# Pacing of the indirect row gathers on the GpSimd queue

A Trainium2 kernel in raw Bass, reviewed for correctness before it was run.

## The reference

~~~python
import numpy as np
import jax
import jax.numpy as jnp
def _softmax(x, axis=-1):
    return jax.nn.softmax(x, axis=axis)
def _gelu(x):
    return jax.nn.gelu(x, approximate=True)
def _silu(x):
    return jax.nn.silu(x)
def _sigmoid(x):
    return jax.nn.sigmoid(x)
def _layernorm(x, axis=-1, eps=1e-05):
    m = jnp.mean(x, axis=axis, keepdims=True)
    v = jnp.var(x, axis=axis, keepdims=True)
    return (x - m) / jnp.sqrt(v + eps)
def _scatter_add(tgt, idx, src, axis=0):
    return tgt.at[idx].add(src)
def _segment_sum(src, seg, n):
    return jax.ops.segment_sum(src, seg, n)
kernel_name = 'mk_gnn_resnorm_d4_gnn_r64_58393f'
def setup_inputs(seed: int=0):
    np.random.seed(seed)
    _w = jnp.asarray
    def _rec_inputs():
        import jax
        import jax.numpy as jnp
        _gk = jax.random.key(seed)
        x = -0.0005121 + 1.001 * jax.random.normal(jax.random.fold_in(_gk, 1), (100000, 64), jnp.float32)
        src = jax.random.randint(jax.random.fold_in(_gk, 2), (25000,), 0, 100000, jnp.int32)
        dst = jnp.minimum((100000 * jax.random.uniform(jax.random.fold_in(_gk, 3), (25000,)) ** 2.0).astype(jnp.int32), 99999)
        _o = jnp.argsort(dst, stable=True)
        src = src[_o]
        dst = dst[_o]
        edge_attr_64 = 4.59472e-05 + 1.00006 * jax.random.normal(jax.random.fold_in(_gk, 12), (25000, 64), jnp.float32)
        return (x, src, dst, edge_attr_64)
    x, src, dst, edge_attr_64 = _rec_inputs()
    def _L0_gnn_setup():
        import jax, jax.numpy as jnp
        import numpy as np
        N_NODES = 50000
        N_EDGES = 12500
        HID = 64
        ALPHA = 0.5
        EPS = 0.1
        key = jax.random.key(seed)
        k1, k2, k3, k4 = jax.random.split(key, 4)
        h = jax.random.normal(k1, (N_NODES, HID), dtype=jnp.float32)
        gate_w = jax.random.normal(k2, (2 * HID, 1), dtype=jnp.float32) * 0.05
        gate_b = jnp.zeros((1,), dtype=jnp.float32)
        src = jax.random.randint(k3, (N_EDGES,), 0, N_NODES, dtype=jnp.int64 if jax.config.jax_enable_x64 else jnp.int32)
        dst = jax.random.randint(k4, (N_EDGES,), 0, N_NODES, dtype=jnp.int64 if jax.config.jax_enable_x64 else jnp.int32)
        return {'h': h, 'gate_w': gate_w, 'gate_b': gate_b, 'src': src, 'dst': dst}
    _L0_gnn_all = _L0_gnn_setup()
    _L0_gnn_in = {k: v for k, v in _L0_gnn_all.items() if k in ('gate_w', 'gate_b')}
    del _L0_gnn_all
    def _L1_gnn_setup():
        import jax, jax.numpy as jnp
        import numpy as np
        N_NODES = 50000
        N_EDGES = 12500
        def gat_layer(x, src, dst, W, a_s, a_d, b, concat):
            N = x.shape[0]
            H, C = a_s.shape
            h = (x @ W).reshape(N, H, C)
            alpha_s = jnp.einsum('nhc,hc->nh', h, a_s)
            alpha_d = jnp.einsum('nhc,hc->nh', h, a_d)
            logits = jax.nn.leaky_relu(alpha_s[src] + alpha_d[dst], 0.2)
            m = jax.ops.segment_max(logits, dst, num_segments=N)
            e = jnp.exp(logits - m[dst])
            s = jax.ops.segment_sum(e, dst, num_segments=N)
            a = e / s[dst]
            out = jax.ops.segment_sum(h[src] * a[:, :, None], dst, num_segments=N)
            out = out.reshape(N, H * C) if concat else out.mean(axis=1)
            return out + b
        key = jax.random.key(seed)
        ks = jax.random.split(key, 10)
        in_c, hid, heads, out_c = (64, 64, 2, 64)
        x = jax.random.normal(ks[0], (N_NODES, in_c), dtype=jnp.float32)
        edge_index = jax.random.randint(ks[1], (2, N_EDGES), 0, N_NODES, dtype=jnp.int64)
        sc = lambda f: 1.0 / np.sqrt(f)
        W1 = jax.random.normal(ks[2], (in_c, heads * hid), dtype=jnp.float32) * sc(in_c)
        as1 = jax.random.normal(ks[3], (heads, hid), dtype=jnp.float32) * sc(hid)
        ad1 = jax.random.normal(ks[4], (heads, hid), dtype=jnp.float32) * sc(hid)
        b1 = jnp.zeros((heads * hid,), dtype=jnp.float32)
        W2 = jax.random.normal(ks[5], (heads * hid, heads * out_c), dtype=jnp.float32) * sc(heads * hid)
        as2 = jax.random.normal(ks[6], (heads, out_c), dtype=jnp.float32) * sc(out_c)
        ad2 = jax.random.normal(ks[7], (heads, out_c), dtype=jnp.float32) * sc(out_c)
        b2 = jnp.zeros((out_c,), dtype=jnp.float32)
        return {'x': x, 'edge_index': edge_index, 'W1': W1, 'as1': as1, 'ad1': ad1, 'b1': b1, 'W2': W2, 'as2': as2, 'ad2': ad2, 'b2': b2}
    _L1_gnn_all = _L1_gnn_setup()
    _L1_gnn_in = {k: v for k, v in _L1_gnn_all.items() if k in ('W1', 'as1', 'ad1', 'b1', 'W2', 'as2', 'ad2', 'b2')}
    del _L1_gnn_all
    def _L2_gnn_setup():
        import jax, jax.numpy as jnp
        import numpy as np
        N_NODES = 50000
        N_EDGES = 12500
        FEAT_DIM = 64
        key = jax.random.key(seed)
        k1, k2, k3 = jax.random.split(key, 3)
        x = jax.random.normal(k1, (N_NODES, FEAT_DIM), dtype=jnp.float32)
        beta = jnp.ones((1,), dtype=jnp.float32)
        row_index = jnp.sort(jax.random.randint(k2, (N_EDGES,), 0, N_NODES, dtype=jnp.int32))
        col_index = jax.random.randint(k3, (N_EDGES,), 0, N_NODES, dtype=jnp.int32)
        return {'x': x, 'beta': beta, 'row_index': row_index, 'col_index': col_index}
    _L2_gnn_all = _L2_gnn_setup()
    _L2_gnn_in = {k: v for k, v in _L2_gnn_all.items() if k in ('beta',)}
    del _L2_gnn_all
    def _L3_gnn_setup():
        import jax, jax.numpy as jnp
        import numpy as np
        N_NODES = 100000
        N_EDGES = 1250000
        D = 64
        key = jax.random.key(seed)
        ks = jax.random.split(key, 8)
        x = jax.random.normal(ks[0], (N_NODES, D), dtype=jnp.float32)
        edge_index = jax.random.randint(ks[1], (2, N_EDGES), 0, N_NODES, dtype=jnp.int64)
        edge_attr = jax.random.normal(ks[2], (N_EDGES, D), dtype=jnp.float32)
        s = 1.0 / np.sqrt(D)
        Wl = jax.random.uniform(ks[3], (D, D), jnp.float32, -s, s)
        bl = jax.random.uniform(ks[4], (D,), jnp.float32, -s, s)
        Wn = jax.random.uniform(ks[5], (D, D), jnp.float32, -s, s)
        bn = jax.random.uniform(ks[6], (D,), jnp.float32, -s, s)
        return {'x': x, 'edge_index': edge_index, 'edge_attr': edge_attr, 'Wl': Wl, 'bl': bl, 'Wn': Wn, 'bn': bn}
    _L3_gnn_all = _L3_gnn_setup()
    _L3_gnn_in = {k: v for k, v in _L3_gnn_all.items() if k in ('Wl', 'bl', 'Wn', 'bn')}
    del _L3_gnn_all
    return {'x': x, 'src': src, 'dst': dst, 'edge_attr_64': edge_attr_64, 'L0_gnn_gate_w': _L0_gnn_in['gate_w'], 'L0_gnn_gate_b': _L0_gnn_in['gate_b'], 'L1_gnn_W1': _L1_gnn_in['W1'], 'L1_gnn_as1': _L1_gnn_in['as1'], 'L1_gnn_ad1': _L1_gnn_in['ad1'], 'L1_gnn_b1': _L1_gnn_in['b1'], 'L1_gnn_W2': _L1_gnn_in['W2'], 'L1_gnn_as2': _L1_gnn_in['as2'], 'L1_gnn_ad2': _L1_gnn_in['ad2'], 'L1_gnn_b2': _L1_gnn_in['b2'], 'L2_gnn_beta': _L2_gnn_in['beta'], 'L3_gnn_Wl': _L3_gnn_in['Wl'], 'L3_gnn_bl': _L3_gnn_in['bl'], 'L3_gnn_Wn': _L3_gnn_in['Wn'], 'L3_gnn_bn': _L3_gnn_in['bn']}
def reference(x, src, dst, edge_attr_64, L0_gnn_gate_w, L0_gnn_gate_b, L1_gnn_W1, L1_gnn_as1, L1_gnn_ad1, L1_gnn_b1, L1_gnn_W2, L1_gnn_as2, L1_gnn_ad2, L1_gnn_b2, L2_gnn_beta, L3_gnn_Wl, L3_gnn_bl, L3_gnn_Wn, L3_gnn_bn):
    import jax
    import jax.numpy as jnp
    def _L0_gnn_ref(h, gate_w, gate_b, src, dst):
        import jax, jax.numpy as jnp
        import numpy as np
        N_NODES = 50000
        N_EDGES = 12500
        HID = 64
        ALPHA = 0.5
        EPS = 0.1
        n_nodes = h.shape[0]
        n_edges = src.shape[0]
        deg = jax.ops.segment_sum(jnp.ones((n_edges,), h.dtype), dst, num_segments=n_nodes)
        norm = jnp.clip(deg, 1.0, None) ** (-0.5)
        b_node = jnp.zeros((n_nodes,), h.dtype)
        w_dst = gate_w[:h.shape[1], 0]
        w_src = gate_w[h.shape[1]:, 0]
        g = jnp.tanh(h[dst] @ w_dst + h[src] @ w_src + gate_b[0])
        e = g * (norm[dst] * norm[src] * ALPHA + (EPS - ALPHA) * b_node[dst] * b_node[src])
        z = jax.ops.segment_sum(h[src] * e[:, None], dst, num_segments=n_nodes)
        return z
    def _L1_gnn_ref(x, edge_index, W1, as1, ad1, b1, W2, as2, ad2, b2):
        import jax, jax.numpy as jnp
        import numpy as np
        N_NODES = 50000
        N_EDGES = 12500
        def gat_layer(x, src, dst, W, a_s, a_d, b, concat):
            N = x.shape[0]
            H, C = a_s.shape
            h = (x @ W).reshape(N, H, C)
            alpha_s = jnp.einsum('nhc,hc->nh', h, a_s)
            alpha_d = jnp.einsum('nhc,hc->nh', h, a_d)
            logits = jax.nn.leaky_relu(alpha_s[src] + alpha_d[dst], 0.2)
            m = jax.ops.segment_max(logits, dst, num_segments=N)
            e = jnp.exp(logits - m[dst])
            s = jax.ops.segment_sum(e, dst, num_segments=N)
            a = e / s[dst]
            out = jax.ops.segment_sum(h[src] * a[:, :, None], dst, num_segments=N)
            out = out.reshape(N, H * C) if concat else out.mean(axis=1)
            return out + b
        N = x.shape[0]
        loops = jnp.arange(N, dtype=edge_index.dtype)
        src = jnp.concatenate([edge_index[0], loops])
        dst = jnp.concatenate([edge_index[1], loops])
        h = gat_layer(x, src, dst, W1, as1, ad1, b1, concat=True)
        out = gat_layer(h, src, dst, W2, as2, ad2, b2, concat=False)
        return out
    def _L2_gnn_ref(x, beta, row_index, col_index):
        import jax, jax.numpy as jnp
        import numpy as np
        N_NODES = 50000
        N_EDGES = 12500
        FEAT_DIM = 64
        N = x.shape[0]
        eps = 1e-08
        xn = x * jax.lax.rsqrt(jnp.sum(x * x, axis=-1, keepdims=True) + eps)
        att = beta[0] * jnp.sum(xn[row_index] * xn[col_index], axis=-1)
        m = jax.ops.segment_max(att, row_index, num_segments=N)
        m = jnp.where(jnp.isfinite(m), m, 0.0)
        e = jnp.exp(att - m[row_index])
        denom = jax.ops.segment_sum(e, row_index, num_segments=N)
        alpha = e / jnp.maximum(denom[row_index], 1e-16)
        out = jax.ops.segment_sum(alpha[:, None] * x[col_index], row_index, num_segments=N)
        return out
    def _L3_gnn_ref(x, edge_index, edge_attr, Wl, bl, Wn, bn):
        import jax, jax.numpy as jnp
        import numpy as np
        N_NODES = 100000
        N_EDGES = 1250000
        D = 64
        src = edge_index[0]
        dst = edge_index[1]
        e_proj = edge_attr @ Wl + bl
        msg = jax.nn.relu(x[src] + e_proj)
        agg = jax.ops.segment_sum(msg, dst, num_segments=x.shape[0])
        return (x + agg) @ Wn + bn
    edge_index = jnp.stack([src, dst])
    x = _layernorm(x + _L0_gnn_ref(x, L0_gnn_gate_w, L0_gnn_gate_b, src, dst), axis=-1)
    x = _layernorm(x + _L1_gnn_ref(x, edge_index, L1_gnn_W1, L1_gnn_as1, L1_gnn_ad1, L1_gnn_b1, L1_gnn_W2, L1_gnn_as2, L1_gnn_ad2, L1_gnn_b2), axis=-1)
    x = _layernorm(x + _L2_gnn_ref(x, L2_gnn_beta, src, dst), axis=-1)
    x = _layernorm(x + _L3_gnn_ref(x, edge_index, edge_attr_64, L3_gnn_Wl, L3_gnn_bl, L3_gnn_Wn, L3_gnn_bn), axis=-1)
    return x
_drawn_inputs = setup_inputs
def setup_inputs(seed=0):
    import zlib
    import numpy as np
    out = dict(_drawn_inputs(seed))
    spreads = {'L1_gnn_b1': (0.0, 0.1), 'L1_gnn_b2': (0.0, 0.1)}
    factors = {'L1_gnn_ad1': 3.495, 'L1_gnn_ad2': 11.552, 'L3_gnn_bl': 5.354}
    for name, (base, spread) in spreads.items():
        noise = np.random.default_rng([zlib.crc32(name.encode()), seed]).standard_normal(out[name].shape)
        drawn = base * np.exp(spread * noise) if base else spread * noise
        out[name] = jnp.asarray(drawn.astype(out[name].dtype))
    for name, factor in factors.items():
        out[name] = (out[name] * factor).astype(out[name].dtype)
    return out
~~~

## The kernel before

This version passed the check below.

Parts that the change does not touch are left out, as marked.

~~~python
from contextlib import ExitStack
import concourse.bass as bass
from concourse import mybir
F32 = mybir.dt.float32
I32 = mybir.dt.int32
BF16 = mybir.dt.bfloat16
ALU = mybir.AluOpType
ACT = mybir.ActivationFunctionType
AX = mybir.AxisListType.X
NODES, EDGES, D, H = 100000, 25000, 64, 2
P = 125
NJ = NODES // P
J = EDGES // P
NC = 8
U = 2
EPS = 1e-5
LINKS_OF_ALSO = 2
START = (20, 40)
GROUPS = (0, 10, 18, 22, 24, 25)
W1ROW, W2ROW = D + 5, 2 * D + 4
NW = W2ROW + 4 + D
SORT = 32768
FAR = 1 << 20
LOW = -1e38
class Chain:
    def __init__(self, eng, sem):
        self.eng, self.sem, self.base, self.n = eng, sem, 0, 0
    def link(self, ins):
        self.n += 1
        ins.then_inc(self.sem, 1)
        self.eng.wait_ge(self.sem, self.base + self.n)
def pairs(eng, chunks, body, chain=None):
    before = chain.n if chain else 0
    body(0, range(2))
    per = chain.n - before if chain else 0
    with eng.Fori(1, chunks // 2) as i:
        if chain:
            total = chain.n
            chain.base, chain.n = (i - 1) * per + total, 0
        body(i, range(2))
        if chain:
            assert chain.n == per
    if chain:
        chain.base, chain.n = 0, total + (chunks // 2 - 1) * per
    if chunks % 2:
        body(chunks // 2, range(1))
def turn(i, rounds, r, u, us):
    return i * 2 * rounds + r * len(us) + u + 1
def skewed(eng, pairs_n, body):
    body(0, True, False)
# ... lines 51 to 76 left out
def build(nc, x, src, dst, edge_attr, gate_w, gate_b, W1, as1, ad1, b1, W2, as2, ad2, b2, beta, Wl, bl, Wn, bn, out):
    ctx = ExitStack()
    with ctx:
        def sb(name, shape, dt=F32):
            return ctx.enter_context(nc.sbuf_tensor(name, shape, dt))
        def sem(name):
            return ctx.enter_context(nc.semaphore(name))
# ... lines 84 to 117 left out
        b2_all = sb("b2_all", [P, D])
        bn_row = sb("bn_row", [1, D])
        bn_all = sb("bn_all", [P, D])
        bl_row = sb("bl_row", [1, D])
        gw = sb("gw", [P, 2, D])
        gb = sb("gb", [P, 1])
        beta_all = sb("beta_all", [P, 1])
        banks = ctx.enter_context(nc.psum_tensor("banks", [128, 8, 512], F32))
        bank = [banks[:, i, :] for i in range(8)]
        s_v, s_g = sems("s_v s_g")
        v = Chain(nc.vector, s_v)
        pool = Chain(nc.gpsimd, s_g)
        X1 = nc.dram_tensor("x1_rows", [NODES, W1ROW], F32).ap()
        H2 = nc.dram_tensor("h2_rows", [NODES, W2ROW], F32).ap()
        X2 = nc.dram_tensor("x2_rows", [NODES, D], F32).ap()
        X3 = nc.dram_tensor("x3_rows", [NODES, D], F32).ap()
        NORM = nc.dram_tensor("norm_rows", [NODES, 1], F32).ap()
        E1 = nc.dram_tensor("x1_edge_rows", [EDGES, W1ROW], F32).ap()
        E2 = nc.dram_tensor("h2_edge_rows", [EDGES, W2ROW], F32).ap()
        EP = nc.dram_tensor("edge_projections", [EDGES, D], F32).ap()
        SORTED = nc.dram_tensor("sorted_pairs", [2, SORT], I32).ap()
        def plane(name, dt=F32):
            return sb(name, [P, J], dt)
        A = sb("edge_rows", [P, J * (W1ROW + D)])
        def rows_of(at, width):
            return A[:, at:at + J * width].rearrange("p (j w) -> p j w", w=width)
        src_i, dst_i, scat_i, src_scat_i = plane("src_i", I32), plane("dst_i", I32), plane("scat_i", I32), plane("src_scat_i", I32)
        xs, xd = rows_of(0, D), rows_of(J * D, D)
        own4 = sb("own4", [P, J, 4])
        x1_in = [t[:, 0:NC * (D + 1)].rearrange("p (c f) -> p c f", f=D + 1)
                 for t in (own4[:, :, :].rearrange("p j a -> p (j a)"), A[:, 2 * J * D:])]
        def edges_of(t):
            return t.rearrange("(p j) -> p j", p=P)
        def gather(g, to, table, idx, done, cols=range(J)):
            for j in cols:
                g.indirect_dma_start(out=to[:, j, :] if len(to.shape) == 3 else to[:, j:j + 1], out_offset=None, in_=table,
                                     in_offset=bass.IndirectOffsetOnAxis(ap=idx[:, j:j + 1], axis=0),
                                     bounds_check=NODES - 1, oob_is_err=False).then_inc(done, 16)
        def scatter(g, table, frm, idx, cols, done):
            for j in range(cols):
                g.indirect_dma_start(out=table, out_offset=bass.IndirectOffsetOnAxis(ap=idx[:, j:j + 1], axis=0),
                                     in_=frm[:, j, :] if len(frm.shape) == 3 else frm[:, j:j + 1], in_offset=None,
                                     bounds_check=NODES - 1, oob_is_err=False).then_inc(done, 16)
        ALL = 16 * J
        s_ends, s_gx = sems("s_ends s_gx")
        s_made, s_const, s_w, s_wd, s_w1sb, s_mixp = sems("s_made s_const s_w s_wd s_w1sb s_mixp")
        loads = [
            (w1_dup[0:D, :], W1), (w1_dup[D:128, :], W1),
            (w2_ext[:, 0:128], W2), (out_w[0:D, :], Wn),
            (att1[:, 0:2, :], as1.unsqueeze(0).to_broadcast([128, H, D])),
            (att1[:, 2:4, :], ad1.unsqueeze(0).to_broadcast([128, H, D])),
            (att2[:, 0:2, :], as2.unsqueeze(0).to_broadcast([128, H, D])),
            (att2[:, 2:4, :], ad2.unsqueeze(0).to_broadcast([128, H, D])),
            (b1_col[:, :], b1.unsqueeze(1)), (b2_row[:, :], b2.unsqueeze(0)), (bn_row[:, :], bn.unsqueeze(0)),
            (b2_all[:, :], b2.unsqueeze(0).to_broadcast([P, D])), (bn_all[:, :], bn.unsqueeze(0).to_broadcast([P, D])),
            (bl_row[:, :], bl.unsqueeze(0)),
            (gw[:, :, :], gate_w.rearrange("(s f) o -> o s f", s=2).to_broadcast([P, 2, D])),
            (gb[:, :], gate_b.unsqueeze(0).to_broadcast([P, 1])),
            (beta_all[:, :], beta.unsqueeze(0).to_broadcast([P, 1])),
        ]
        with nc.Block() as block:
            @block.sync
            def _(sp):
                sp.dma_start(src_i[:, :], edges_of(src)).then_inc(s_ends, 16)
                sp.dma_start(dst_i[:, :], edges_of(dst)).then_inc(s_ends, 16)
                for to, frm in loads:
                    sp.dma_start(to, frm).then_inc(s_w, 16)
                sp.wait_ge(s_made, 1)
                for h in range(2):
# ... lines 187 to 191 left out
                for h in range(2):
                    half = slice(h * D, h * D + D)
                    sp.dma_start(wn_pair[half, half], out_w[:, :]).then_inc(s_wd, 16)
                for to, frm, times, width in ((wn_bias, bias_parts[0], NC, D), (wl_bias, bias_parts[1], NC, D), (h2_bias, bias_parts[2], 3, W2ROW)):
                    for k in range(3):
                        sp.dma_start(to[k:k + 1, :].rearrange("o (c f) -> o c f", f=width),
                                     frm[:, k].unsqueeze(1).to_broadcast([1, times, width])).then_inc(s_wd, 16)
                sp.wait_ge(s_wd, (4 + 1 + 2 + 9) * 16)
            @block.gpsimd
            def _(g):
# ... lines 202 to 206 left out
                g.wait_ge(s_ends, 2 * 16)
                gather(g, xs, x, src_i, s_gx, range(START[0]))
            @block.vector
            def _(dve):
                for t in (w1_t_diag, wl_diag, wa_pair, wn_pair):
                    dve.memset(t[:, :], 0.0)
                dve.memset(wn_diag[:, :], 0.0).then_inc(s_made, 1)
                dve.wait_ge(s_w, 16 * len(loads))
                for k in range(4):
                    part = slice((k % H) * D, (k % H) * D + D)
# ... lines 217 to 251 left out
                v.link(dve.memset(ones3[:, :], 1.0))
                for row, to, w in ((bn_row, bias_parts[0], D), (bl_row, bias_parts[1], D), (bias_row, bias_parts[2], W2ROW)):
                    v.link(dve.tensor_copy(rest[:, 0:w], row[:, 0:w]))
                    for k in range(3):
                        v.link(dve.tensor_copy(piece[:, 0:w], rest[:, 0:w]))
                        v.link(dve.tensor_copy(to[:, k], piece[:, 0:w]))
                        v.link(dve.tensor_tensor(rest[:, 0:w], rest[:, 0:w], piece[:, 0:w], ALU.subtract))
                for u in range(U):
# ... lines 260 to 263 left out
            def _(pe):
                pe.wait_ge(s_w, 16 * len(loads))
                pe.wait_ge(s_const, 1)
                pe.transpose(bank[0][:, 0:D], w1_dup[0:D, :], ident[0:D, 0:D]).then_inc(s_mixp, 1)
# ... lines 268 to 283 left out
        NCH = NJ // NC
# ... lines 285 to 294 left out
        def is_first(i):
            return isinstance(i, int) and i == 0
        def is_at(i, n):
            return isinstance(i, int) and i == n
        def h2_slot(c):
            return bank[4 + c // 3][0:P, c % 3 * W2ROW:c % 3 * W2ROW + W2ROW]
# ... lines 301 to 306 left out
        def transposed_act(u):
            return nc.scalar.copy(x_t[u][:, :].rearrange("f (b n) -> f b n", b=2), banks[0:D + 1, 4 + 2 * u:6 + 2 * u, 0:NC // 2 * P])
        def add_bias(pe, to, bias):
            pe.matmul(to, ones3[:, 0:P], bias, start=True, stop=False)
        sn = phase("node", "centred squares squares2 var var2 dev dev2 x1 turned turned_sb x1_rows product terms row x2", "loaded x1_out h2_out x2_out")
        product = [banks[0:P, 2 * h:2 * h + 2, 0:2 * NW].rearrange("p b (c w) -> p b c w", w=NW) for h in range(2)]
        NPAIRS = NCH // 2
        def half(t, h):
            return t[:, h * NC // 2:(h + 1) * NC // 2, :].rearrange("p (b c) w -> p b c w", c=2)
        def nodes_sp(sp):
# ... lines 317 to 324 left out
            def store_x2(i):
                for u in range(U):
                    sp.wait_ge(sn.x2, 2 * i + u + 1)
                    sp.dma_start(node_rows(X2, i, u, D), flat(r_x2[u][:, :, :])).then_inc(sn.x2_out[u], 16)
            def load_next(i):
                for u in range(U):
# ... lines 331 to 434 left out
        def x3_sp(sp):
            def body(i, a, b):
                for u in range(U):
                    if a:
                        if b:
                            sp.wait_ge(sx3.x3, 2 * i - 1 + u)
                        sp.dma_start(flat(r_x2[u][:, :, :]), node_rows(X2, i, u, D)).then_inc(sx3.loaded[u], 16)
                    if b:
                        if not a:
# ... lines 444 to 470 left out
        OUT_SPLIT = NPAIRS * 3 // 5
# ... lines 472 to 570 left out
        ECH = J // NC
        def chunk(t, i, u):
            return t[:, bass.ds((2 * i + u) * NC, NC)] if len(t.shape) == 2 else t[:, bass.ds((2 * i + u) * NC, NC), :]
        def tall(row):
            return row[:, :].unsqueeze(1).to_broadcast([P, NC, D])
        def dots_dve(dve, products, chunks):
            start = v.n
            with nc.vector.Fori(chunks[0], chunks[1]) as i:
                v.base, v.n = (i - chunks[0]) * 2 + start, 0
                for tmp, a, b, _ in products:
                    other = tall(b) if len(b.shape) == 2 else b[:, bass.ds(i * NC, NC), :]
                    done = dve.tensor_tensor(tmp[:, :, :], a[:, bass.ds(i * NC, NC), :], other, ALU.mult)
                v.link(done)
                for tmp, _, _, to in products:
                    done = dve.tensor_reduce(to[:, bass.ds(i * NC, NC)], tmp[:, :, :], AX, ALU.add)
                v.link(done)
            v.base, v.n = 0, start + 2 * (chunks[1] - chunks[0])
        def transpose_dve(dve, ins):
            ins.then_inc(s_tin, 1)
            crossings["dve"] += 1
            dve.wait_ge(s_tout, crossings["dve"])
        def transpose_pe(pe, frm, rows, cols):
            crossings["pe"] += 1
            pe.wait_ge(s_tin, crossings["pe"])
            pe.transpose(bank[0][0:cols, 0:rows], frm, ident[0:rows, 0:rows]).then_inc(s_tout, 1)
        def segments_dve(dve):
            dve.tensor_tensor(cont[:, :], key[:, :], key_prev[:, :], ALU.is_equal)
# ... lines 598 to 608 left out
        def segments_pe(pe):
            for _ in range(2):
                transpose_pe(pe, cross_in[0:P, :], P, 128)
        def carry_dve(dve, ends, n, kind, to):
            transpose_dve(dve, dve.tensor_copy(cross_in[0:P, 0:n], ends))
            if kind == "hold":
                v.link(dve.memset(crossed[0:n, P:P + 1], 0.0))
                transpose_dve(dve, dve.tensor_tensor_scan(crossed[0:n, P - 1::-1], pass_r_t[0:n, ::-1], bank[0][0:n, P - 1::-1], 0.0, ALU.mult, ALU.add))
            else:
                first = LOW if kind == "max" else 0.0
                v.link(dve.memset(crossed[0:n, 0:1], first))
                transpose_dve(dve, dve.tensor_tensor_scan(
                    crossed[0:n, 1:P + 1], (pen_f_t if kind == "max" else pass_f_t)[0:n, :], bank[0][0:n, 0:P], first,
                    ALU.add if kind == "max" else ALU.mult, ALU.max if kind == "max" else ALU.add))
            v.link(dve.tensor_copy(to, bank[0][0:P, 0:n]))
        def carry_pe(pe, n, kind):
            transpose_pe(pe, cross_in[0:P, 0:n], P, n)
            transpose_pe(pe, crossed[0:n, 1:P + 1] if kind == "hold" else crossed[0:n, 0:P], n, P)
        def over_segments(dve, kind, ws):
# ... lines 628 to 639 left out
            v.link(done)
            at, n = 0 if kind == "hold" else J - 1, len(ws)
            for k, w in enumerate(ws):
                done = dve.tensor_copy(ends[:, k:k + 1], w[:, at:at + 1])
# ... lines 644 to 654 left out
        def sum_rows_dve(dve, rows, carry):
# ... lines 656 to 658 left out
            carry_dve(dve, rows[:, J - 1, :], D, "sum", carry[:, :])
        def add_carry(dve, to, rows, carry, i, u, tmp):
            v.link(dve.tensor_tensor(tmp, wide(chunk(reach_f, i, u)), tall(carry), ALU.mult))
            v.link(dve.tensor_tensor(to, chunk(rows, i, u), tmp, ALU.add))
        SF, SLOT_BITS = SORT // 128, SORT.bit_length() - 1
        F_BITS = SF.bit_length() - 1
# ... lines 665 to 671 left out
        FULL = EDGES // SF
# ... lines 673 to 682 left out
        STEPS = list(sort_steps())
        CUT = STEPS.index(("direct", SLOT_BITS - 1))
        PARTS = ((0, CUT), (CUT, len(STEPS)))
# ... lines 686 to 688 left out
        def sort_sp(sp):
            sp.wait_ge(s_sfill, 1)
            for to, frm in ((ki_srt, src), (di_srt, dst)):
                sp.dma_start(to[0:FULL, :], frm[0:FULL * SF].rearrange("(p f) -> p f", f=SF)).then_inc(s_sl, 16)
                sp.dma_start(to[FULL:FULL + 1, 0:EDGES - FULL * SF], frm[FULL * SF:EDGES].unsqueeze(0)).then_inc(s_sl, 16)
        def sort_store_sp(sp):
            sp.wait_ge(s_sorted, 2)
# ... lines 696 to 711 left out
        def sort_dve(dve, part, to_k, to_d):
            now, turns = 0, turns_before(part[0])
            for n in range(*part):
                what, bit = STEPS[n]
                hand_over = n + 1 < len(STEPS) and STEPS[n + 1][0] == "turn"
                k0, k1, d0, d1 = (t[:, :] for t in (k_srt[now], k_srt[1 - now], d_srt[now], d_srt[1 - now]))
                if what == "direct":
# ... lines 719 to 748 left out
        def sort_pe(pe, part):
            now, turns = 0, turns_before(part[0])
            for what, _ in STEPS[part[0]:part[1]]:
                if what == "turn":
                    turns += 1
                    pe.wait_ge(s_stin, turns)
                    for h in range(SF // 128):
                        part = slice(h * 128, h * 128 + 128)
                        pe.transpose(bank[0][:, part], k_srt[now][:, part], ident[:, :])
                        ins = pe.transpose(bank[0][:, SF + h * 128:SF + h * 128 + 128], d_srt[now][:, part], ident[:, :])
                    ins.then_inc(s_stout, 1)
                if what != "direct":
                    now = 1 - now
        s_idx, s_pre, s_deg, s_sd, s_ninit = sems("s_idx s_pre s_deg s_sd s_ninit")
        fill = e_dup[0][:, :, :, :].rearrange("p c h f -> p (c h f)")[:, 0:NJ]
        def load_order(sp, keys, done):
            sp.dma_start(key_i[:, :], edges_of(keys)).then_inc(done, 16)
            sp.dma_start(prev_i[1:P, :], keys[J - 1:EDGES - 1].rearrange("(p j) -> p j", j=J)).then_inc(done, 16)
            sp.dma_start(prev_i[0:1, 1:J], keys[0:J - 1].unsqueeze(0)).then_inc(done, 16)
            sp.dma_start(next_i[0:P - 1, :], keys[1:EDGES - J + 1].rearrange("(p j) -> p j", j=J)).then_inc(done, 16)
            sp.dma_start(next_i[P - 1:P, 0:J - 1], keys[EDGES - J + 1:EDGES].unsqueeze(0)).then_inc(done, 16)
        def order_dve(dve):
            dve.tensor_copy(key[:, :], key_i[:, :])
            dve.tensor_copy(key_prev[:, :], prev_i[:, :])
            v.link(dve.tensor_copy(key_next[:, :], next_i[:, :]))
            segments_dve(dve)
        def last_only(dve, to, tmp):
            v.link(dve.tensor_scalar(tmp, more[:, :], float(FAR), None, ALU.mult))
            v.link(dve.tensor_tensor(tmp, key[:, :], tmp, ALU.add))
            v.link(dve.tensor_copy(to, tmp))
        with nc.Block() as block:
            @block.gpsimd
            def _(g):
                gather(g, xs, x, src_i, s_gx, range(START[0], START[1]))
            @block.sync
            def _(sp):
                sp.wait_ge(s_pre, 1)
                load_order(sp, dst, s_idx)
                sp.wait_ge(s_pre, 2)
                sp.dma_start(NORM.rearrange("(p j) o -> p (j o)", p=P), fill).then_inc(s_ninit, 16)
                sp.wait_ge(s_ninit, 16)
            @block.vector
            def _(dve):
                dve.memset(prev_i[:, :], -1)
                dve.memset(next_i[:, :], -1).then_inc(s_pre, 1)
                dve.memset(fill, 1.0).then_inc(s_pre, 1)
                v.link(dve.memset(norm_d[:, :], 1.0))
                dve.wait_ge(s_idx, 5 * 16)
                order_dve(dve)
                over_segments(dve, "sum", [norm_d[:, :]])
                v.link(dve.tensor_scalar(norm_d[:, :], norm_d[:, :], 1.0, None, ALU.max))
                dve.tensor_copy(norm_s[:, :], norm_d[:, :]).then_inc(s_deg, 1)
                dve.wait_ge(s_sd, 1)
                v.link(dve.reciprocal(norm_d[:, :], norm_s[:, :]))
                over_segments(dve, "hold", [norm_d[:, :]])
                last_only(dve, scat_i[:, :], heads[0][:, :])
            @block.scalar
            def _(act):
                act.wait_ge(s_deg, 1)
                nc.scalar.activation(norm_s[:, :], norm_s[:, :], ACT.Sqrt).then_inc(s_sd, 1)
            @block.tensor
            def _(pe):
                segments_pe(pe)
                over_segments_pe(pe, "sum", 1)
                over_segments_pe(pe, "hold", 1)
        s_gn, s_sn = sems("s_gn s_sn")
        def gate_dots(dve, i):
            dve.wait_ge(s_gx, 2 * ALL)
            products = ((e_dup[0], xd, 0, heads[0]), (e_dup[1], xs, 1, heads[1]))
            cols = bass.ds(i * NC, NC)
            for tmp, rows, k, _ in products:
                done = dve.tensor_tensor(tmp[:, :, 1, :], rows[:, cols, :], gw[:, k, :].unsqueeze(1).to_broadcast([P, NC, D]), ALU.mult)
            v.link(done)
            for tmp, _, _, to in products:
                done = dve.tensor_reduce(to[:, cols], tmp[:, :, 1, :], AX, ALU.add)
            v.link(done)
        with nc.Block() as block:
            @block.gpsimd
            def _(g):
                gather(g, xs, x, src_i, s_gx, range(START[1], J))
                gather(g, xd, x, dst_i, s_gx)
                scatter(g, NORM, norm_d, scat_i, J, s_sn)
                g.wait_ge(s_sn, ALL)
                gather(g, norm_s, NORM, src_i, s_gn)
                g.wait_ge(s_gx, 2 * ALL)
                g.wait_ge(s_gn, ALL)
            @block.sync
            def _(sp):
                nodes_sp(sp)
            @block.vector
            def _(dve):
                nodes_dve(dve, gate_dots)
            @block.scalar
            def _(act):
                nodes_act(act)
            @block.tensor
            def _(pe):
                nodes_pe(pe)
        def edge_rows(t, i, u, width):
            return t.rearrange("(p j) f -> p (j f)", p=P)[:, bass.ds((2 * i + u) * NC * width, NC * width)]
        def centre_dve(dve, s, i, us):
            for u in us:
                v.link(dve.tensor_reduce(n_mean[u][:, :], n_in[u][:, :, :], AX, ALU.add))
                v.link(dve.tensor_scalar(n_mean[u][:, :], n_mean[u][:, :], -1.0 / D, None, ALU.mult))
                dve.tensor_tensor(n_c[u][:, :, :], n_in[u][:, :, :], wide(n_mean[u][:, :]), ALU.add).then_inc(s.centred, 1)
        def deviation_dve(dve, s, i, us, r=0, rounds=1):
            for u in us:
                dve.wait_ge(s.squares, turn(i, rounds, r, u, us))
                dve.tensor_reduce(n_var[u][:, :], n_sq[u][:, :, :], AX, ALU.add).then_inc(s.var, 1)
        def inverse_dve(dve, s, i, us, u, r=0, rounds=1):
            dve.wait_ge(s.dev, turn(i, rounds, r, u, us))
            v.link(dve.reciprocal(n_r[u][:, :], n_sd[u][:, :]))
        def deviation_act(act, s, i, us, r=0, rounds=1, frm=None):
            for u in us:
# ... lines 863 to 866 left out
            for u in us:
                act.wait_ge(s.var, turn(i, rounds, r, u, us))
                nc.scalar.activation(n_sd[u][:, :], n_var[u][:, :], ACT.Sqrt, bias=eps[0:P, :]).then_inc(s.dev, 1)
        def transpose_pairs(pe, frm, to):
            for c in range(NC // 2):
                done = pe.transpose(to[:, c * P:(c + 1) * P], flat(frm[:, 2 * c:2 * c + 2, :]), ident[0:P, 0:P])
            return done
        def product_pairs(pe, u, w, to, alone=True):
            for c in range(NC // 2):
                done = pe.matmul(to[0:P, c * 128:(c + 1) * 128], n_t[u][:, c * P:(c + 1) * P], w[:, :], start=alone, stop=alone or c == NC // 2 - 1)
            return done
        def scatter_pass(s, parts):
            def program(g):
                def body(i, us):
                    for rows_ready, table, rows, idx, done in parts:
                        for u in us:
                            g.wait_ge(rows_ready, turn(i, 1, 0, u, us))
                            scatter(g, table, rows[u], idx[:, (2 * i + u) * NC:(2 * i + u + 1) * NC], NC, done[u])
                for i in range((ECH + 1) // 2):
                    body(i, range(min(U, ECH - 2 * i)))
# ... lines 887 to 930 left out
        with nc.Block() as block:
            @block.vector
            def _(dve):
# ... lines 934 to 936 left out
                v.link(dve.tensor_tensor(heads[0][:, :], heads[0][:, :], norm_s[:, :], ALU.mult))
                v.link(dve.tensor_tensor(xs, xs, wide(heads[0][:, :]), ALU.mult))
                sum_rows_dve(dve, xs, carry_rows[0])
                def body(i, us):
                    for u in us:
                        add_carry(dve, n_in[u][:, :, :], xs, carry_rows[0], i, u, n_out[u][:, :, :])
                        v.link(dve.tensor_tensor(n_in[u][:, :, :], n_in[u][:, :, :], chunk(xd, i, u), ALU.add))
                        if not is_first(i):
                            dve.wait_ge(s0.turned, 2 * i - 1 + u)
# ... lines 946 to 971 left out
            def _(pe):
# ... lines 973 to 984 left out
                pairs(nc.tensor, ECH, body)
            def store_pass(sp, s, table, rows, width):
                def body(i, us):
                    for u in us:
                        sp.wait_ge(s.row, turn(i, 1, 0, u, us))
                        sp.dma_start(edge_rows(table, i, u, width), flat(rows[u][:, :, :])).then_inc(s.stored[u], 16)
                pairs(nc.sync, ECH, body)
                for u in range(U):
# ... lines 993 to 1041 left out
        SHARE = 2 * J // 5
        GPSIMD_COLS, VECTOR_COLS = slice(0, SHARE), slice(SHARE, J)
# ... lines 1044 to 1052 left out
        def weigh3(eng, chain, at):
            return eng.tensor_tensor(xc[:, at, :], xc[:, at, :], wide(heads[0][:, at]), ALU.mult)
        with nc.Block() as block:
            @block.gpsimd
            def _(g):
                g.iota(gray_i[:, :], pattern=[[1, SF]], base=0, channel_multiplier=SF).then_inc(s_sio, 1)
                gather(g, xa, X1, src_i, s1.gathered)
                g.wait_ge(s1.gathered, ALL)
                g.wait_ge(s1.exps, 1)
# ... lines 1062 to 1088 left out
            def _(pe):
# ... lines 1090 to 1093 left out
                def body(i, us):
# ... lines 1095 to 1101 left out
                    for u in us:
# ... lines 1103 to 1105 left out
                        for c in range(NC):
                            if c % 3 == 0:
                                cols = min(3, NC - c) * W2ROW
                                add_bias(pe, bank[4 + c // 3][0:P, 0:cols], h2_bias[:, 0:cols])
                            done = pe.matmul(h2_slot(c), turned_pair[u][c // 4][:, c % 4 * P:c % 4 * P + P], heads_w[:, :],
                                             start=False, stop=c % 3 == 2 or c == NC - 1)
# ... lines 1112 to 1114 left out
            def _(act):
                attention_act(act, s1)
                def body(i, us):
# ... lines 1118 to 1122 left out
                    for u in us:
                        act.wait_ge(s1.h2, turn(i, 1, 0, u, us))
                        if not is_first(i):
                            act.wait_ge(s1.stored[u], 16 * i)
                            act.wait_ge(s1.scattered[u], 16 * NC * i)
                        for b, cols in enumerate((3, 3, 2)):
                            at = bank[4 + b][0:P, 0:cols * W2ROW]
                            nc.scalar.copy(own4[:, bass.ds((2 * i + u) * NC + 3 * b, cols), :], at.rearrange("p (c w) -> p c w", w=W2ROW)[:, :, 2 * D:W2ROW])
                            done = nc.scalar.copy(flat(r_h2[u][:, 3 * b:3 * b + cols, :]), at)
                        done.then_inc(s1.row, 1)
                pairs(nc.scalar, ECH, body)
# ... lines 1134 to 1158 left out
        with nc.Block() as block:
            @block.gpsimd
            def _(g):
                gather(g, ha, H2, src_i, s2.gathered)
                g.wait_ge(s2.gathered, ALL)
                g.wait_ge(s2.weights, H)
                weigh2(g, pool, GPSIMD_COLS).then_inc(s_shared, 1)
                scatter_pass(s2, [(s2.row, X2, r_x2, scat_i, s2.scattered)])(g)
            @block.vector
            def _(dve):
# ... lines 1169 to 1209 left out
                act.wait_ge(s_sorted, 2)
                project_act(act)
                attention_act(act, s2)
                pairs(nc.scalar, ECH, lambda i, us: deviation_act(act, s2, i, us))
            @block.sync
            def _(sp):
                sort_store_sp(sp)
                project_sp(sp)
                def body(i, us):
                    for u in us:
                        if not is_first(i):
                            sp.wait_ge(s2.centred, 2 * i - 1 + u)
                        sp.dma_start(flat(r_x1[u][:, :, :]), edge_rows(E1, i, u, W1ROW)).then_inc(s2.loaded[u], 16)
                        sp.dma_start(flat(r_h2[u][:, :, :]), edge_rows(E2, i, u, W2ROW)).then_inc(s2.loaded[u], 16)
                pairs(nc.sync, ECH, body)
        s3 = phase("cos", "ordered outside norms roots logits exps centred squares var dev x3", "scattered")
        groups = list(zip(GROUPS, GROUPS[1:]))
        s3_got = [sem(f"s_cos_got{n}") for n in range(len(groups))]
        xr, xc = rows_of(0, D), rows_of(J * D, D)
        col_i = norm_s[:, :].bitcast(I32)
        with nc.Block() as block:
            @block.sync
            def _(sp):
                sp.wait_ge(s3.outside, 1)
                load_order(sp, SORTED[0, 0:EDGES], s3.ordered)
                sp.dma_start(col_i, edges_of(SORTED[1, 0:EDGES])).then_inc(s3.ordered, 16)
                x3_sp(sp)
            @block.gpsimd
            def _(g):
                g.wait_ge(s3.ordered, 6 * 16)
                for n, (start, end) in enumerate(groups):
                    cols = range(start * NC, end * NC)
                    gather(g, xr, X2, key_i, s3_got[n], cols)
                    gather(g, xc, X2, col_i, s3_got[n], cols)
                for n, (start, end) in enumerate(groups):
                    g.wait_ge(s3_got[n], 2 * 16 * NC * (end - start))
                g.wait_ge(s3.exps, 1)
                weigh3(g, pool, GPSIMD_COLS).then_inc(s_shared, 1)
                x3_stored(g)
                scatter_pass(s3, [(s3.x3, X3, r_x3, src_scat_i, s3.scattered)])(g)
            @block.vector
            def _(dve):
                dve.memset(prev_i[:, :], -1)
                dve.memset(next_i[:, :], -1).then_inc(s3.outside, 1)
                dve.wait_ge(s3.ordered, 6 * 16)
                order_dve(dve)
                last_only(dve, src_scat_i[:, :], heads[0][:, :])
                x3_dve(dve)
                for n, (start, end) in enumerate(groups):
                    dve.wait_ge(s3_got[n], 2 * 16 * NC * (end - start))
                    dots_dve(dve, ((n_sq[0], xr, xr, tops[0]), (n_sq[1], xc, xc, tops[1]), (n_in[0], xr, xc, heads[0])),
                             (start, end))
                dve.tensor_copy(dens[0][:, :], tops[0][:, :]).then_inc(s3.norms, 1)
                dve.wait_ge(s3.roots, 1)
                for t in tops:
                    v.link(dve.reciprocal(t[:, :], t[:, :]))
                    v.link(dve.tensor_tensor(heads[0][:, :], heads[0][:, :], t[:, :], ALU.mult))
                v.link(dve.tensor_scalar(heads[0][:, :], heads[0][:, :], beta_all[:, :], None, ALU.mult))
                v.link(dve.tensor_copy(tops[0][:, :], heads[0][:, :]))
                over_segments(dve, "max", [tops[0][:, :]])
                over_segments(dve, "hold", [tops[0][:, :]])
                dve.tensor_tensor(heads[0][:, :], heads[0][:, :], tops[0][:, :], ALU.subtract).then_inc(s3.logits, 1)
                dve.wait_ge(s3.exps, 1)
                v.link(dve.tensor_copy(dens[0][:, :], heads[0][:, :]))
                over_segments(dve, "sum", [dens[0][:, :]])
                v.link(dve.tensor_scalar(dens[0][:, :], dens[0][:, :], 1e-16, None, ALU.max))
                v.link(dve.reciprocal(dens[0][:, :], dens[0][:, :]))
                v.link(weigh3(dve, v, VECTOR_COLS))
                dve.wait_ge(s_shared, 3)
                sum_rows_dve(dve, xc, carry_rows[0])
                x3_stored(dve)
                def body(i, us):
                    for u in us:
                        add_carry(dve, n_in[u][:, :, :], xc, carry_rows[0], i, u, n_out[u][:, :, :])
                        v.link(dve.tensor_tensor(n_in[u][:, :, :], n_in[u][:, :, :], wide(chunk(dens[0], i, u)), ALU.mult))
                        v.link(dve.tensor_tensor(n_in[u][:, :, :], n_in[u][:, :, :], chunk(xr, i, u), ALU.add))
# ... lines 1286 to 1311 left out
        with nc.Block() as block:
# ... lines 1313 to 1325 left out
            def _(g):
                gather(g, xs, X3, src_i, s4.gathered)
                gather(g, xd, X3, dst_i, s4.gathered_dst)
                for part in outs:
                    out_stored(g, part)
                scatter_pass(s4, [(s4.row, out, n_out, scat_i, s4.scattered)])(g)
            @block.vector
            def _(dve):
# ... lines 1334 to 1339 left out
                def message(i, us):
                    for u in us:
                        dve.wait_ge(s4.loaded[u], 16 * i + 16)
                        v.link(dve.tensor_tensor(n_sq[u][:, :, :], n_in[u][:, :, :], chunk(xs, i, u), ALU.add))
                        dve.tensor_scalar(chunk(xs, i, u), n_sq[u][:, :, :], 0.0, None, ALU.max).then_inc(s4.msg, 1)
                pairs(nc.vector, ECH, message, v)
                dve.wait_ge(s4.msg, ECH)
                sum_rows_dve(dve, xs, carry_rows[0])
                out_stored(dve, outs[0])
                out_dve(dve, outs[1])
                dve.wait_ge(s4.gathered_dst, ALL)
                out_stored(dve, outs[1])
                def body(i, us):
                    for u in us:
                        add_carry(dve, n_c[u][:, :, :], xs, carry_rows[0], i, u, n_sq[u][:, :, :])
                        dve.tensor_tensor(n_in[u][:, :, :], n_c[u][:, :, :], chunk(xd, i, u), ALU.add).then_inc(s4.x, 1)
                    for u in us:
                        dve.wait_ge(s4.y, turn(i, 1, 0, u, us))
                        v.link(dve.tensor_tensor(n_in[u][:, :, :], cols3(bank[2 + u][0:P, :]), chunk(xd, i, u), ALU.add))
                        v.link(dve.tensor_tensor(n_in[u][:, :, :], n_in[u][:, :, :], tall(bn_all), ALU.add))
                    centre_dve(dve, s4, i, us)
# ... lines 1361 to 1394 left out
_INS = ['x', 'src', 'dst', 'edge_attr_64', 'L0_gnn_gate_w', 'L0_gnn_gate_b', 'L1_gnn_W1', 'L1_gnn_as1', 'L1_gnn_ad1', 'L1_gnn_b1', 'L1_gnn_W2', 'L1_gnn_as2', 'L1_gnn_ad2', 'L1_gnn_b2', 'L2_gnn_beta', 'L3_gnn_Wl', 'L3_gnn_bl', 'L3_gnn_Wn', 'L3_gnn_bn']
def kernel(**inputs):
# ... lines 1397 to 1402 left out
    for name in _INS:
        a = np.ascontiguousarray(inputs[name])
        arrays[f"in_{name}_dram"] = a
        args.append(nc.dram_tensor(f"in_{name}_dram", a.shape, mybir.dt.from_np(a.dtype), kind="ExternalInput").ap())
    out = nc.dram_tensor("out_dram", (100000, 64), mybir.dt.float32, kind="ExternalOutput").ap()
# ... lines 1408 to 1411 left out
~~~

## The change

The change limits how far the GpSimd queue runs ahead when it issues the one-column indirect gathers. From the 33rd gather of a call onwards, before every group of `NC` columns, `gather` waits on its own completion semaphore until the count is about `LAG` gathers behind the one being issued. A new argument `landed` tells `gather` how many gathers an earlier call already charged to the same semaphore. Data consumers keep their existing waits for full totals.

~~~diff
--- before.py
+++ after.py
@@ -13,8 +13,9 @@
 J = EDGES // P
 NC = 8
 U = 2
 EPS = 1e-5
+LAG = 32
 LINKS_OF_ALSO = 2
 START = (20, 40)
 GROUPS = (0, 10, 18, 22, 24, 25)
 W1ROW, W2ROW = D + 5, 2 * D + 4
@@ -147,10 +148,12 @@
         x1_in = [t[:, 0:NC * (D + 1)].rearrange("p (c f) -> p c f", f=D + 1)
                  for t in (own4[:, :, :].rearrange("p j a -> p (j a)"), A[:, 2 * J * D:])]
         def edges_of(t):
             return t.rearrange("(p j) -> p j", p=P)
-        def gather(g, to, table, idx, done, cols=range(J)):
+        def gather(g, to, table, idx, done, cols=range(J), landed=0):
             for j in cols:
+                if (j - cols[0]) % NC == 0 and j >= cols[0] + LAG:
+                    g.wait_ge(done, 16 * (landed + j - cols[0] - LAG))
                 g.indirect_dma_start(out=to[:, j, :] if len(to.shape) == 3 else to[:, j:j + 1], out_offset=None, in_=table,
                                      in_offset=bass.IndirectOffsetOnAxis(ap=idx[:, j:j + 1], axis=0),
                                      bounds_check=NODES - 1, oob_is_err=False).then_inc(done, 16)
         def scatter(g, table, frm, idx, cols, done):
@@ -778,9 +781,9 @@
             v.link(dve.tensor_copy(to, tmp))
         with nc.Block() as block:
             @block.gpsimd
             def _(g):
-                gather(g, xs, x, src_i, s_gx, range(START[0], START[1]))
+                gather(g, xs, x, src_i, s_gx, range(START[0], START[1]), START[0])
             @block.sync
             def _(sp):
                 sp.wait_ge(s_pre, 1)
                 load_order(sp, dst, s_idx)
@@ -824,10 +827,10 @@
             v.link(done)
         with nc.Block() as block:
             @block.gpsimd
             def _(g):
-                gather(g, xs, x, src_i, s_gx, range(START[1], J))
-                gather(g, xd, x, dst_i, s_gx)
+                gather(g, xs, x, src_i, s_gx, range(START[1], J), START[1])
+                gather(g, xd, x, dst_i, s_gx, range(J), J)
                 scatter(g, NORM, norm_d, scat_i, J, s_sn)
                 g.wait_ge(s_sn, ALL)
                 gather(g, norm_s, NORM, src_i, s_gn)
                 g.wait_ge(s_gx, 2 * ALL)
@@ -1239,9 +1242,9 @@
                 g.wait_ge(s3.ordered, 6 * 16)
                 for n, (start, end) in enumerate(groups):
                     cols = range(start * NC, end * NC)
                     gather(g, xr, X2, key_i, s3_got[n], cols)
-                    gather(g, xc, X2, col_i, s3_got[n], cols)
+                    gather(g, xc, X2, col_i, s3_got[n], cols, len(cols))
                 for n, (start, end) in enumerate(groups):
                     g.wait_ge(s3_got[n], 2 * 16 * NC * (end - start))
                 g.wait_ge(s3.exps, 1)
                 weigh3(g, pool, GPSIMD_COLS).then_inc(s_shared, 1)
~~~

## The check

The check is the build for the chip, then a run in the instruction-level simulator with its race detector on. The run must end, and the outputs must be finite and agree with the reference within bounds. The ways it can end:

A. it passes
B. a data race: two accesses to the same memory (SBUF, PSUM or DRAM) that nothing orders, a PSUM bank conflict among them
C. a semaphore race: a wait that different increments can meet, or an increment or clear that is not ordered with a wait and can change what the wait sees
D. deadlock or hang: instructions wait on each other for ever, whether the build finds the cycle, the simulator stops, or the run times out
E. NaN or inf turns up in an output or on the way
F. wrong values: finite, but they differ from the reference by more than the check allows
G. a read of memory that was never written or still holds another tile's data, or an access out of bounds
H. the build refuses the kernel: no space, an operand or instruction that the hardware rules do not allow, or a check of the builder such as low-precision accumulation
I. the chip stops the program with an error

## The review, before the run

The change adds no buffer and moves no data. It adds waits inside `gather`, so the risks are unreachable counts, wrong offsets, and what the new waits mean while gathers are in flight.

**Reachability.** Before column `j`, a call has issued `j - cols[0]` gathers on top of `landed`. The wait asks for `16 * (landed + j - cols[0] - LAG)`, which is 32 gathers fewer than were issued. No later instruction is needed to meet it, so the GpSimd queue cannot block itself.

- `range(START[0])` and `range(20, 40)` have 20 columns each and never reach `cols[0] + LAG`.
- `range(START[1], J)` with `landed` 40 first waits at j=72 for 16*40 = 640, with 72 gathers issued. Its last wait is at j=192 for 16*160.
- `xd` with `landed` 200 first waits at j=32 for 3200, with 232 issued. Its last wait is at j=192 for 16*360.
- `norm_s` on `s_gn`, `xa` on `s1.gathered` and `ha` on `s2.gathered` start from zero. Their first wait is for 0 and is met at once.
- In the cosine stage the group sizes are 80, 64, 32, 16 and 8. `xc` passes `len(cols)` because `xr` charged the same `s3_got[n]`. Only the 80- and 64-column groups wait.
- The last stage uses `s4.gathered` and `s4.gathered_dst` separately, so `landed=0` is right for each.

**Cross-engine cycles.** The gathers depend on index loads and row tables already finished by an earlier block or wait, such as `g.wait_ge(s3.ordered, 6 * 16)`. The scatter to `NORM` still follows the `xd` gathers in program order, and `g.wait_ge(s_sn, ALL)` is unchanged. No producer waits on a gather that is now held back.

**Data ordering.** Consumers still wait for everything: `dve.wait_ge(s_gx, 2 * ALL)`, `g.wait_ge(s1.gathered, ALL)`, and `2 * 16 * NC * (end - start)` per group. Totals, destinations and bounds are unchanged. Numerics, shapes, PSUM and SBUF space are untouched.

**What the new waits mean.** This place deserves the least trust. At j=72 the wait is `s_gx >= 640` while 72 gathers, worth 1152, are charged to that one semaphore. No earlier `g.wait_ge` names `s_gx`.

Where gathers that it counts are still in flight, a partial count is not tied to a fixed prefix of them. Each gather posts its 16 as separate completions from 16 DMA engines. The Trainium skill's DMA page says that two DMAs in flight on one semaphore can fill each other's count, and that being on one queue does not order their completion. Any of the later gathers in flight can then supply part of the count. The same question stands at `s_gx >= 3200` with 232 issued, and at `s3_got[0] >= 128` with 40 issued.

For pacing alone this is harmless to the values, because no data is read on the strength of these waits. A race detector that judges semaphores does not need a data access, however. A wait that several unordered increments can meet is itself the fault.

In the code shown, the earlier version avoids this shape. It waits for everything charged to a DMA semaphore, or keeps one semaphore per slot or group: `s3_got = [sem(...) for n in range(len(groups))]`, `gathered` beside `gathered_dst`, `loaded[u]`, `stored[u]`. A single cumulative cosine semaphore would have been simpler if partial counts were acceptable.

The way it would pass is a detector that treats descriptors of the one GpSimd queue as completing in issue order. Then each partial count names a fixed prefix of gathers. No line of the kernel closes that question.

Chances: A 0.31, B 0.02, C 0.61, D 0.03, E 0.00, F 0.01, G 0.00, H 0.01, I 0.01.

Forecast: C.

## The result

The version failed with a semaphore race.

~~~text
SemaphoreRace: Pool (I-739) waits for semaphore $103 s_gx >= 1280, which can be met by Pool (I-636) (incremented it to 1280) and also by Pool (I-736) (incremented it to 1792): on hardware the wait may pass after either.
~~~

## Why

The fault is the partial wait that the change puts inside `gather`:

`if (j - cols[0]) % NC == 0 and j >= cols[0] + LAG:`
`g.wait_ge(done, 16 * (landed + j - cols[0] - LAG))`

The numbers in the message give the place. In `gather(g, xs, x, src_i, s_gx, range(START[1], J), START[1])`, `cols[0]` and `landed` are both 40, so the wait before column j asks for 16 * (j - 32). A count of 1280 is 16 * 80, so j is 112.

By then 112 gathers (columns 0 to 111, over three blocks) have been charged to `s_gx`, and 112 * 16 is 1792. The two increments in the message fit this. I-636 brings the count to 1280 and is the 80th gather, column 79. I-736 brings it to 1792 and is the 112th, column 111, the last issued before the wait. The distance between them is 512, which is 32 gathers, or `LAG`.

Taken in issue order, the wait would say that the first 80 gathers have landed. The semaphore counts completions without saying whose they are. Up to this point every `g.wait_ge` on `s_gx` is partial, so none of them forces every outstanding gather to land. An increment from any of the 32 later gathers can therefore supply part of the 1280. The tool reports this as a wait that different increments can meet.

The `landed` arguments are not the cause. They keep the counts right: 40 for the rest of `xs`, 200 for `xd`, and `len(cols)` for `xc`. Without them the waits would ask for smaller counts and would still be partial. The call with `START[0]` has 20 columns and never reaches the wait.

The same shape recurs in the 200-column `xd`, `norm_s`, `xa` and `ha` gathers, in both last-stage gathers, and in the 80- and 64-column cosine groups. Removing only the wait at column 112 would leave those standing.

No repair is shown. The repair with run evidence behind it is to remove the two lines, which gives back the version that passed and has no pacing.

A small repair that keeps a bound is to wait for everything charged so far, once per `LAG` columns (not run):

`if j > cols[0] and (j - cols[0]) % LAG == 0:`
`g.wait_ge(done, 16 * (landed + j - cols[0]))`

That count is reached only when every gather issued on `done` has landed, so it does not depend on completion order. It would cure the ambiguity instead of hiding it. The price is that the queue drains every 32 columns within a call.

Keeping an overlapped window would need separate semaphores. With four in rotation, batch b of `NC` columns charges number b % 4 and first waits for all that was charged to it. The final consumer waits would then cover all four (not run).

One thing is not settled. The waits at columns 72 to 104, for 640 up to 1152, have the same form, yet the message names 1280. Nothing shown says why the detector named that one, nor whether it would name others after it.

## On a chip

By the code, wrong values are unlikely on a chip: in the code shown no data is read on the strength of these partial waits, and the consumers shown still wait for full totals such as `dve.wait_ge(s_gx, 2 * ALL)`. The ambiguity itself is real there: the Trainium skill's DMA page says that 16 engines post their completions independently and that a later DMA on the same semaphore can fill an earlier one's count. The wait therefore bounds the number of missing completions but does not prove that a given gather is done; no chip run is shown.

## The review in hindsight

The forecast was right. The deciding step was to set each wait's count against the number of gathers already issued, and then to ask whether the count was tied to a fixed set of them. It also separated harmless values from a detector that "does not need a data access", which kept the safe consumer waits from closing the question.

One small difference remains. The review worked its example at column 72 of the `xs` call, while the tool named the wait at column 112 of the same call, with 1280 against 1792 issued. The semaphore and the form of the wait are the same, and nothing shown explains why the earlier waits were not the ones reported.

## What to carry to other kernels

When a change adds pacing on a DMA semaphore, compare each wait's count with everything issued on that semaphore before the wait. If the count is smaller, later transfers may supply part of it, and being on one queue does not make their completions ordered. Wait for the total charged so far, or give each batch in flight its own semaphore and wait for all that was charged to it. Here the checker objected to such a wait although no data in the code shown is read on the strength of it.
